# A change to a kernel

A Trainium2 kernel in raw Bass. Each change is traced through the code before it is run; then its result is given, and at the end why.

## The inputs

From the reference program:

~~~python
kernel_name = 'mk_conv_preact_d2_conv_nchw64_7ad1c0'
_drawn_inputs = setup_inputs
def setup_inputs(seed: int = 0):
    np.random.seed(seed)
    _w = jnp.asarray
    def _rec_inputs():
        import jax
        import jax.numpy as jnp
        _gk = jax.random.key(seed)
        x = -7.109e-05 + 0.9999 * jax.random.normal(jax.random.fold_in(_gk, 1), (16, 64, 256, 256), jnp.float32)
        return x
    x = _rec_inputs()
    def _L0_conv_setup():
        import jax, jax.numpy as jnp
        import numpy as np
        N_HEADS = 4
        key = jax.random.key(seed)
        k1, k2, k3 = jax.random.split(key, 3)
        x = jax.random.normal(k1, (16, 64, 256, 256), dtype=jnp.float32)
        weight_re = jax.random.normal(k2, (4, 16, 16, 32, 17), dtype=jnp.float32) * 0.01
        weight_im = jax.random.normal(k3, (4, 16, 16, 32, 17), dtype=jnp.float32) * 0.01
        bias = jnp.zeros((64, 1, 1), dtype=jnp.float32)
        return {'x': x, 'weight_re': weight_re, 'weight_im': weight_im, 'bias': bias}
    _L0_conv_all = _L0_conv_setup()
    _L0_conv_in = {k: v for k, v in _L0_conv_all.items() if k in ('weight_re', 'weight_im', 'bias', )}
    del _L0_conv_all
    def _L1_conv_setup():
        import jax, jax.numpy as jnp
        import numpy as np
        M_PER_GROUP = 16
        EPS = 0.001
        key = jax.random.key(seed)
        x = jax.random.normal(key, (32, 64, 64, 256), dtype=jnp.float32)
        return {'x': x}
    _L1_conv_all = _L1_conv_setup()
    _L1_conv_in = {k: v for k, v in _L1_conv_all.items() if k in ()}
    del _L1_conv_all
    return {
        "x": x,
        "L0_conv_weight_re": _L0_conv_in["weight_re"],
        "L0_conv_weight_im": _L0_conv_in["weight_im"],
        "L0_conv_bias": _L0_conv_in["bias"],
    }
def setup_inputs(seed=0):
    import zlib
    import numpy as np
    out = dict(_drawn_inputs(seed))
    spreads = {'L0_conv_bias': (0.0, 0.1)}
    factors = {'L0_conv_weight_re': 8.0, 'L0_conv_weight_im': 8.0}
    for name, (base, spread) in spreads.items():
        noise = np.random.default_rng([zlib.crc32(name.encode()), seed]).standard_normal(out[name].shape)
        drawn = base * np.exp(spread * noise) if base else spread * noise
        out[name] = jnp.asarray(drawn.astype(out[name].dtype))
    for name, factor in factors.items():
        out[name] = (out[name] * factor).astype(out[name].dtype)
    return out
~~~

## The kernel

This version passes the check below. Parts that the changes do not touch are left out, as marked.

~~~python
import concourse.bass as bass
from concourse import mybir
from contextlib import ExitStack
import numpy as np
P = 128
HEADS, HC = 4, 16
PAIRS = HC // 2
H = W = 256
KX, KY = 32, 17
KH, KW = 2 * KX, 2 * KY
KG, KA = 4, 8
AREA = H * W
GROUP = 2 * AREA
M = 16
BL = 32
EPS_GN, EPS_W = 1e-5, 1e-3
RW = PAIRS * KY
COLS = dict(hc=2 * KH, ew=2 * KW, hb=2 * H, e0=W, e1=W, rot=P, fold=KW + 1, eye=P, eye32=2 * BL, dc=1, hk=1, hh=1,
            sgn=1, dcrow=1, pick=PAIRS, weigh=KW, ones=P, mean=P)
def columns():
    at, out = 0, {}
    for name, n in COLS.items():
        out[name] = (at, at + n)
        at += n
    return out, at
def tables():
    where, n = columns()
    t = np.zeros((P, n), np.float64)
    def put(name, a, rows=slice(0, P)):
        t[rows, where[name][0]:where[name][1]] = a.reshape(a.shape[0], -1)
    th = 2 * np.pi / H
    hk = np.concatenate([np.cos(th * np.outer(np.arange(KX), np.arange(H))),
                         np.sin(th * np.outer(np.arange(KX), np.arange(H)))])
    wj = np.concatenate([np.cos(th * np.outer(np.arange(KY), np.arange(W))),
                         np.sin(th * np.outer(np.arange(KY), np.arange(W)))])
    cj = np.tile(np.where(np.arange(KY) == 0, 1.0, 2.0), 2) / AREA
    cj[KY] = 0.0
    put("hc", hk.T.reshape(2, P, KH).transpose(1, 0, 2))
    put("ew", wj.T.reshape(2, P, KW).transpose(1, 0, 2))
    hb = np.zeros((2, KH, 2, H))
    hb[0, :, 0], hb[1, :, 1] = hk, hk
    put("hb", hb.reshape(P, 2 * H))
    put("e0", cj[:, None] * wj, slice(0, KW))
    put("e1", cj[:, None] * wj, slice(1, KW + 1))
    rot = np.zeros((P, P))
    for c in range(2):
        for k in range(KX):
            rot[KH * c + KX + k, KH * c + k] = -1.0
            rot[KH * c + k, KH * c + KX + k] = 1.0
    put("rot", rot)
    fold = np.zeros((P, KW + 1))
    fold[np.arange(KW + 1), np.arange(KW + 1)] = 1.0
    fold[KH + np.arange(KW + 1), np.arange(KW + 1)] = 1.0
    put("fold", fold)
    put("eye", np.eye(P))
    put("eye32", np.tile(np.eye(BL), (P // BL, 2)))
    dc = np.zeros((P, 1))
    dc[[0, KH]] = 1.0
    put("dc", dc)
    norm = np.tile(np.concatenate([[H], np.full(KX - 1, H / 2), [0], np.full(KX - 1, H / 2)]), 2)[:, None]
    put("hk", norm / (2 * H))
    put("hh", norm / 2)
    put("sgn", np.tile(np.repeat([-1.0, 1.0], HC), KG)[:, None])
    rows = np.arange(P)
    put("dcrow", np.where(rows < HC, -float(AREA), 0.0)[:, None])
    put("pick", (rows[:, None] // 2 % PAIRS == np.arange(PAIRS)).astype(float))
    put("weigh", np.tile(2 * cj, (P, 1)))
    put("ones", np.ones((P, P)))
    put("mean", np.repeat(dc, P, 1) / GROUP)
    return t.astype(np.float32)
class Chain:
    def __init__(self, eng, sem):
        self.eng, self.sem, self.n, self.i, self.k, self.n0 = eng, sem, 0, None, 0, 0
    def value(self):
        return self.n if self.i is None else self.i * self.k + self.n
    def __call__(self, ins):
        ins.then_inc(self.sem, 1)
        self.n += 1
        self.eng.wait_ge(self.sem, self.value())
    def enter(self, i, k):
        self.i, self.k, self.n0 = i, k, self.n
    def leave(self, trips):
        assert self.n - self.n0 == self.k, (self.n, self.n0, self.k)
        self.n, self.i = self.n0 + self.k * trips, None
def whiten_kernel(nc, x, w_re, w_im, bias, table, out):
    f32 = mybir.dt.float32
    ALU, ACT, AX = mybir.AluOpType, mybir.ActivationFunctionType, mybir.AxisListType
    B = x.shape[0]
    NU, NP = B * HEADS, B * HEADS * PAIRS
    ROWS = B * HEADS * HC * H
    DENOM = ROWS - 1.0
    where, ncols = columns()
    ds = bass.ds
    x_v = x.rearrange("b c (t p) w -> p (b c) t w", p=P)
    out_v = out.rearrange("b c (t p) w -> p (b c) t w", p=P)
    xh_d = nc.dram_tensor("xh_d", (NU, P, PAIRS, W), f32, kind="Internal").ap()
    gram_d = nc.dram_tensor("gram_d", (NU, P, PAIRS * 2 * BL), f32, kind="Internal").ap()
    spec_d = nc.dram_tensor("spec_d", (2, PAIRS, 2, NU, KX, KY), f32, kind="Internal").ap()
    conv_d = nc.dram_tensor("conv_d", (HEADS, B, 2, 2, KX, PAIRS, KY), f32, kind="Internal").ap()
    cov_d = nc.dram_tensor("cov_d", (P, 2, BL), f32, kind="Internal").ap()
    inv_d = nc.dram_tensor("inv_d", (2 * W // BL, M, M), f32, kind="Internal").ap()
    ctx = ExitStack()
    with ctx:
        def sb(name, shape):
            return ctx.enter_context(nc.sbuf_tensor(name, shape, f32))
        def sem(name):
            return ctx.enter_context(nc.semaphore(name))
        bank = [ctx.enter_context(nc.psum_tensor(f"bank{i}", [P, 512], f32)) for i in range(8)]
        tab = sb("tab", [P, ncols])
        reg1 = sb("reg1", [P, NP * KW])
        reg2 = sb("reg2", [P, max(NP * KW, 3 * 4352 + 2 * B * 136)])
        reg3 = sb("reg3", [P, max(NP * KY, 8192 + 512)])
        def T(name, rows=P):
            a, b = where[name]
            return tab[0:rows, a:b]
        def cut(reg, at, *shape):
            n = int(np.prod(shape))
            v = reg[:, at:at + n]
            if len(shape) > 1:
                names = [f"d{i}" for i in range(len(shape))]
                v = v.rearrange(f"p ({' '.join(names)}) -> p {' '.join(names)}",
                                **{k: s for k, s in zip(names[1:], shape[1:])})
            return v, at + n
        hc = T("hc").rearrange("p (t k) -> p t k", t=2)
        ew = T("ew").rearrange("p (t j) -> p t j", t=2)
        D, _ = cut(reg1, 0, NP, KW)
        C, _ = cut(reg2, 0, NP, KW)
# ... lines 128 to 130 left out
        x_in, _ = cut(reg3, 0, 16, 2, W)
        CTf, _ = cut(reg3, 0, NP, KY)
        CT = CTf.rearrange("p (b h c) k -> p b h c k", h=HEADS, c=PAIRS)
# ... lines 134 to 137 left out
        x_re, _ = cut(reg3, 0, 16, 2, W)
        xh = sb("xh", [P, PAIRS, W])
        psu = sb("psu", [P, PAIRS, KY])
# ... lines 141 to 143 left out
        ssq_part = sb("ssq_part", [P, NP])
        flat = lambda t: t.rearrange("p a b -> p (a b)")
        xh_f, xht_f, gmask_f = flat(xh[:, :, :]), xht[:, :, :, :].rearrange("p a b c -> p (a b c)"), flat(gmask[:, :, :])
        root_in, root_out, r0 = (xh_f[:, i * NP:i * NP + NP] for i in range(3))
        aug = xh_f[0:M, 3 * 512:4 * 512].rearrange("p (a b) -> p a b", a=M)
        step_ = xht_f[0:M, :].rearrange("p (a b) -> p a b", a=M)
        pick = gmask_f[:, 0:NP].rearrange("p (u n) -> p u n", n=PAIRS)
        m0_row, r0_row = xht_f[:, 0:NU], xht_f[:, NU:2 * NU]
        sneg = xht_f[0:1, 0:W]
        work = gmask_f[:, 0:15 * KW].rearrange("p (a b) -> p a b", b=KW)
        inv = gmask_f[0:M, 0:M * M].rearrange("p (a b) -> p a b", a=M)
        m0, ssq, tmp = sb("m0", [P, NP]), sb("ssq", [P, NP]), sb("tmp", [P, NP])
        m1, r1, r1sq = m0, ssq, ssq_part
# ... lines 157 to 160 left out
        R = R[0:KW + 1]
        qt, qtp = sb("qt", [KW, KW + 1]), sb("qtp", [KW, P])
        cov, covg = sb("cov", [P, 2 * BL]), sb("covg", [P, 2 * BL])
        fac = sb("fac", [M, M])
        whit, msum, mwhit = sb("whit", [P, 2, P]), sb("msum", [P, 2, P]), sb("mwhit", [P, W])
        o_sb, a = cut(reg1, 0, 4, 4, W) if NP >= 256 else cut(sb("o_buf", [P, 4096]), 0, 4, 4, W)
        big = reg1 if NP >= 256 else sb("p2_buf", [P, 5120])
        a = a if NP >= 256 else 0
        v_sb, a = cut(big, a, 2, 512)
        xt_sb, a = cut(big, a, 2, 2, 512)
        wr, a = cut(big, a, 2, 2, P)
        wp, a = cut(big, a, 2, 2, P)
        cs, a = cut(big, a, 4, KW)
        names = """tab_in beta_in beta_zero
            x_in0 x_in1 x_in2 x_in3 x_used0 x_used1 x_used2 x_used3 gram_mm gram_copied xh_mm xh_copied xt_mm xt_copied d_mm d_copied
            xh_out0 xh_out1 gram_out diag_done dve_chain act_chain pool_chain pe_chain
# ... lines 177 to 179 left out
            crs_in0 crs_in1 gram_in0 gram_in1 cr_ready q_mm q_read gram_used
            qacc_ready qt_mm qt_ready r_mm r_ready cov_mm cov_ready cov_stored aug_in inv_ready inv_stored whit_zero whit_in
            ms_mm ms_ready mw_mm mw_ready
            cs_ready w_scaled w_ready x_re_in0 x_re_in1 x_re_in2 x_re_in3 v_mm v_copied xt2_mm xt2_copied o_mm o_ready x_re_used0 x_re_used1 x_re_used2 x_re_used3
            out_stored0 out_stored1 out_stored2 out_stored3""".split()
        HEAD = dict(sync=dict(ps_stored=1),
                    tensor=dict(x_used0=1, x_used1=1, x_used2=1, x_used3=1, q_mm=2, v_mm=4, xt2_mm=4, o_mm=4,
                                x_re_used0=1, x_re_used1=1, x_re_used2=1, x_re_used3=1),
                    scalar=dict(xh_copied=2, gram_copied=2, rot2_act=1, xt2_copied=2, v_copied=2, xh_out0=1,
                                xh_out1=1, gram_out=1, out_stored0=1, out_stored1=1, out_stored2=1, out_stored3=1),
                    vector=dict(xt_copied=2, d_copied=1, diag_done=1, rot_read=1, q_read=2, o_ready=4),
                    gpsimd=dict(gram_used=2, w_ready=2))
        START = {name: k for starts in HEAD.values() for name, k in starts.items()}
        S = {n: sem(n) for n in names}
        def nth(name, n):
            return S[name], START.get(name, 0) + n
        def head_start(eng, which):
            for name, k in HEAD[which].items():
                eng.sem_inc(S[name], k)
        block = ctx.enter_context(nc.Block())
        @block.sync
        def _(sp):
            head_start(sp, "sync")
            sp.dma_start(tab[:, :], table).then_inc(S["tab_in"], 16)
            sp.wait_ge(*nth("beta_zero", 1))
            for c in range(2):
                sp.dma_start(beta[KH * c:KH * c + 1, :],
                             bias.rearrange("(n c) a b -> c (n a b)", c=2)[c:c + 1, :],
                             allow_slow_non_contiguous=True).then_inc(S["beta_in"], 16)
            def loads(u):
                for j in range(4):
                    sp.wait_ge(*nth(f"x_used{j}", u))
                    sp.dma_start(x_in[:, 4 * j:4 * j + 4], x_v[:, ds(u * HC + 4 * j, 4)]).then_inc(S[f"x_in{j}"], 16)
            def spectra_out(u):
                sp.wait_ge(*nth("rot_read", u + 1))
                for c in range(2):
                    for s in range(2):
                        row = KH * c + KX * s
                        sp.dma_start(spec_d[s, :, c, ds(u, 1)].rearrange("n u k y -> k (n u) y"),
                                     psu[row:row + KX]).then_inc(S["ps_stored"], 16)
            loads(0)
            with sp.Fori(1, NU) as u:
                loads(u)
                spectra_out(u - 1)
            spectra_out(NU - 1)
            for n in ("xh_out0", "xh_out1", "gram_out"):
                sp.wait_ge(*nth(n, 16 * NU))
            sp.wait_ge(*nth("ps_stored", 16 * 4 * NU))
            for h in range(HEADS + 1):
                if h < HEADS:
# ... lines 230 to 252 left out
                    sp.dma_start(CT[:, :, h - 1].rearrange("p b c k -> p b (c k)"),
                                 conv_d[h - 1].rearrange("b c r k n y -> (c r k) b (n y)")).then_inc(S["conv_in"], 16)
            sp.wait_ge(*nth("c_ready", 1))
            with sp.Fori(0, NU // 2) as t:
                for e in range(2):
                    sp.wait_ge(*nth("q_mm", t * 2 + e - 1))
                    sp.wait_ge(*nth("gram_used", t * 2 + e - 1))
# ... lines 260 to 278 left out
            for half in range(2):
                for s in range(2):
                    for q in range(4):
                        g = 8 * half + 4 * s + q
                        row = BL * q + M * s
                        sp.dma_start(whit[row:row + M, half, row:row + M], inv_d[g]).then_inc(S["whit_in"], 16)
            sp.wait_ge(*nth("ms_ready", 1))
            def load(t, j):
                sp.dma_start(x_re[:, 2 * j:2 * j + 2], x_v[:, ds(t * 8 + 2 * j, 2)]).then_inc(S[f"x_re_in{j}"], 16)
            def store(t, j):
                sp.wait_ge(*nth("o_ready", t * 8 + 2 * j + 2))
                sp.dma_start(out_v[:, ds(t * 8 + 2 * j, 2)],
                             o_sb[:, j].rearrange("p (c r) w -> p c r w", c=2)).then_inc(S[f"out_stored{j}"], 16)
            for j in range(4):
                load(0, j)
# ... lines 294 to 300 left out
            for j in range(4):
                sp.wait_ge(*nth(f"out_stored{j}", 16 * (NP // 4)))
        @block.tensor
        def _(pe):
            head_start(pe, "tensor")
            mm = nc.tensor.matmul
            pe.wait_ge(*nth("tab_in", 16))
            one = dict(start=True, stop=True)
            def products(u, q):
                if q % 2 == 0:
                    pe.wait_ge(*nth(f"x_in{q // 2}", u * 16 + 16))
                    pe.wait_ge(*nth("gram_copied", u * 4 + q // 2 - 1))
                for half in range(2):
                    for c in range(2):
# ... lines 315 to 319 left out
                if q % 2 == 1:
                    ins.then_inc(S["gram_mm"], 1)
                pe.wait_ge(*nth("xh_copied", u * PAIRS + q - 1))
                for t in range(2):
                    for c in range(2):
# ... lines 325 to 327 left out
            def transposes(u, q):
                pe.wait_ge(*nth("xt_copied", u * PAIRS + q - 1))
                pe.wait_ge(*nth("xh_copied", u * PAIRS + q + 1))
                for half in range(2):
                    ins = mm(bank[4 + q % 2][:, P * half:P * half + P], xh[:, q, P * half:P * half + P], T("eye"),
                             start=half == 0, stop=True, is_transpose=True, skip_group_check=True)
                ins.then_inc(S["xt_mm"], 1)
# ... lines 335 to 345 left out
            def turned(u):
                pe.wait_ge(*nth("d_copied", u + 1))
                pe.wait_ge(*nth("rot_read", u))
                mm(bank[7][:, 0:PAIRS * KY].rearrange("p (n y) -> p n y", y=KY), T("rot"),
                   D[:, ds(u * PAIRS, PAIRS), KY:KW], **one).then_inc(S["rot_mm"], 1)
            def unit(u, first=False):
                for q in range(PAIRS):
                    products(u, q)
                    if q >= 1:
                        transposes(u, q - 1)
                    elif not first:
                        transposes(u - 1, PAIRS - 1)
                    if q >= 2:
                        spectrum(u, q - 2)
                    elif not first:
                        spectrum(u - 1, PAIRS - 2 + q)
                    if q == 4 and not first:
                        turned(u - 1)
# ... lines 364 to 371 left out
            mm(bank[0][:, 0:NP], T("mean"), D[:, :, 0], **one).then_inc(S["stat_mm"], 1)
            mm(bank[1][:, 0:NP], T("ones"), ssq_part[:, :], **one).then_inc(S["stat_mm"], 1)
            for h in range(HEADS):
                pe.wait_ge(*nth("signed", h + 1))
# ... lines 376 to 389 left out
            with pe.Fori(0, NP // 32) as t:
                for e in range(2):
                    pe.wait_ge(*nth("rot2_act", t * 2))
                    mm(bank[2 + e][:, 0:16 * KY], T("rot"),
                       CTf[:, ds(t * 32 + 16 * e, 16)].rearrange("p n y -> p (n y)"), **one).then_inc(S["rot2_mm"], 1)
            pe.wait_ge(*nth("c_ready", 1))
            mm(bank[0][:, 0:NP], T("mean"), C[:, :, 0], **one).then_inc(S["m1_mm"], 1)
            pe.wait_ge(*nth("var_ready", 1))
            mm(bank[1][:, 0:NP], T("ones"), tmp[:, :], **one).then_inc(S["var_mm"], 1)
            with pe.Fori(0, NU // 2) as t:
                for e in range(2):
                    pe.wait_ge(*nth(f"crs_in{e}", t * 16 + 16))
                    pe.wait_ge(*nth("cr_ready", t * 2 + e + 1))
                    pe.wait_ge(*nth("q_read", t * 2 + e - 1))
                    for q in range(PAIRS):
                        c = q % 2
# ... lines 406 to 408 left out
            pe.wait_ge(*nth("qacc_ready", 1))
            nc.tensor.transpose(bank[0][0:KW, 0:P], qacc[:, W:W + KW], T("eye")).then_inc(S["qt_mm"], 1)
            pe.wait_ge(*nth("qt_ready", 1))
            mm(bank[1][0:KW + 1, 0:W], T("fold"), qacc[:, 0:W], start=True, stop=False)
            mm(bank[1][0:KW + 1, 0:W], qt[:, :], T("e0", KW), start=False, stop=True).then_inc(S["r_mm"], 1)
            pe.wait_ge(*nth("r_ready", 1))
            for half in range(2):
# ... lines 416 to 434 left out
            pe.wait_ge(*nth("mw_ready", 1))
            def expand(t, q):
                pe.wait_ge(*nth("cs_ready", t * 4 + q + 1))
                pe.wait_ge(*nth("v_copied", t * 4 + q - 1))
                mm(bank[q % 2][0:KW, :], cs[:, q], T("hb"), **one).then_inc(S["v_mm"], 1)
            def turn(t, q):
                pe.wait_ge(*nth(f"x_re_in{q}", t * 16 + 16))
                for half in range(2):
                    pe.wait_ge(*nth("xt2_copied", t * 8 + 2 * q + half - 1))
                    for c in range(2):
                        for r in range(2):
                            mm(bank[2 + half][:, H * c + P * r:H * c + P * r + P],
                               x_re[:, 2 * q + c, r, P * half:P * half + P], T("eye"), start=c == 0 and r == 0,
                               stop=False, is_transpose=True, skip_group_check=True)
                    pe.wait_ge(*nth("v_copied", t * 4 + q + 1))
                    mm(bank[2 + half][:, :], T("e0", KW)[:, P * half:P * half + P], v_sb[0:KW, q % 2],
                       start=False, stop=True, skip_group_check=True).then_inc(S["xt2_mm"], 1)
            def whitened(t, q):
                e = q % 2
                pe.wait_ge(*nth("w_ready", t * 4 + q + 1))
                pe.wait_ge(*nth("xt2_copied", t * 8 + 2 * q + 2))
                for c in range(2):
                    pe.wait_ge(*nth("o_ready", t * 8 + 2 * q + c - 3))
                    for r in range(2):
                        for half in range(2):
                            ins = mm(bank[4 + 2 * e + c][:, W * r + P * half:W * r + P * half + P],
                                     xt_sb[:, e, half, H * c + P * r:H * c + P * r + P], wp[:, e, half],
                                     start=r == 0 and half == 0, stop=True, skip_group_check=True)
                            if c == 0 and r == 0 and half == 0:
                                ins.then_inc(S[f"x_re_used{q}"], 1)
                    ins.then_inc(S["o_mm"], 1)
            def four(t, first=False, last=False):
                for q in range(4):
                    turn(t, q)
                    if q < 3:
                        expand(t, q + 1)
                    elif not last:
                        expand(t + 1, 0)
                    if q >= 1:
                        whitened(t, q - 1)
                    elif not first:
                        whitened(t - 1, 3)
            expand(0, 0)
            four(0, first=True)
            with pe.Fori(1, NP // 4 - 1) as t:
                four(t)
            four(NP // 4 - 1, last=True)
            whitened(NP // 4 - 1, 3)
        def root(act, n, a):
            act.wait_ge(*nth("root_wanted", n))
            nc.scalar.activation(root_out[0:a.shape[0], 0:a.shape[1]], a, ACT.Sqrt).then_inc(S["root_done"], 1)
        @block.scalar
        def _(act):
            head_start(act, "scalar")
            copy = lambda o, i, **k: nc.scalar.activation(o, i, ACT.Copy, **k)
            with act.Fori(0, NU) as u:
                for q in range(PAIRS):
                    if q % 4 == 0:
                        act.wait_ge(*nth(f"xh_out{q // 4}", u * 16))
                    act.wait_ge(*nth("xh_mm", u * PAIRS + q + 1))
                    copy(xh[:, q], bank[2 + q % 2][:, 0:W]).then_inc(S["xh_copied"], 1)
                    if q % 2 == 1:
                        j = q // 2
                        if j == 0:
                            act.wait_ge(*nth("gram_out", u * 16))
                            act.wait_ge(*nth("diag_done", u))
                        act.wait_ge(*nth("gram_mm", u * 4 + j + 1))
                        for i in range(4):
                            r = slice(BL * i, BL * i + BL)
                            ins = copy(gram[r, 2 * j:2 * j + 2].rearrange("p n (f b) -> p (n f) b", f=2),
                                       bank[j % 2][r, :].rearrange("p (n b) -> p n b", b=P)[:, :, BL * i:BL * i + BL])
                        ins.then_inc(S["gram_copied"], 1)
                    if q % 4 == 3:
                        j = q // 4
                        act.wait_ge(*nth("xh_copied", u * PAIRS + q + 1))
                        act.dma_start(xh_d[ds(u, 1), :, 4 * j:4 * j + 4].rearrange("u p a w -> (u p) a w"),
                                      xh[:, 4 * j:4 * j + 4]).then_inc(S[f"xh_out{j}"], 16)
                act.wait_ge(*nth("gram_copied", u * 4 + 4))
                act.dma_start(gram_d[ds(u, 1)].rearrange("u p a -> (u p) a"),
                              flat(gram[:, :, :])).then_inc(S["gram_out"], 16)
            root(act, 1, root_in[:, :])
            for h in range(HEADS):
                if h >= 1:
                    act.wait_ge(*nth("conv_stored", h * (16 * 2 * KG)))
                for a in range(KA):
                    for part, (y0, y1) in enumerate(((0, 9), (9, KY))):
                        act.wait_ge(*nth("mode_mm", h * 2 * KA + 2 * a + part + 1))
                        for g in range(2):
                            ins = copy(modes_out[32 * g:32 * g + B, :, a, :, y0:y1],
# ... lines 524 to 526 left out
            with act.Fori(0, NP // 32) as t:
                for e in range(2):
                    act.wait_ge(*nth("rot2_mm", t * 2 + e + 1))
                    copy(C[:, ds(t * 32 + 16 * e, 16), KY:KW],
                         bank[2 + e][:, 0:16 * KY].rearrange("p (n y) -> p n y", y=KY),
                         scale=-1.0).then_inc(S["rot2_act"], 1)
            root(act, 2, root_in[:, :])
            act.wait_ge(*nth("qt_mm", 1))
            copy(qtp[:, :], bank[0][0:KW, 0:P]).then_inc(S["act_chain"], 1)
            act.wait_ge(*nth("ms_mm", 1))
            copy(msum[:, :, :].rearrange("p a b -> p (a b)"), bank[3][:, 0:W]).then_inc(S["ms_ready"], 1)
            root(act, 3, root_in[0:M, 0:M])
            act.wait_ge(*nth("mw_mm", 1))
            copy(mwhit[:, :], bank[4][:, 0:W], scale=1.0 / ROWS).then_inc(S["mw_ready"], 1)
            def scaled(t, q):
                act.wait_ge(*nth("w_ready", t * 4 + q - 1))
                copy(wr[:, q % 2].rearrange("p a b -> p (a b)"), flat(whit[:, :, :]),
                     scale=r1[:, ds(t * 4 + q, 1)]).then_inc(S["w_scaled"], 1)
            def expanded(t, q):
                act.wait_ge(*nth("v_mm", t * 4 + q + 1))
                act.wait_ge(*nth("xt2_mm", t * 8 + 2 * q - 2))
                copy(v_sb[0:KW, q % 2], bank[q % 2][0:KW, :]).then_inc(S["v_copied"], 1)
            def four(t, last=False):
                for q in range(4):
                    act.wait_ge(*nth("o_mm", t * 8 + 2 * q - 2))
                    for half in range(2):
                        act.wait_ge(*nth("xt2_mm", t * 8 + 2 * q + half + 1))
                        copy(xt_sb[:, q % 2, half], bank[2 + half][:, :]).then_inc(S["xt2_copied"], 1)
                    if not (last and q == 3):
                        n, m = (t, q + 1) if q < 3 else (t + 1, 0)
                        expanded(n, m)
                        scaled(n, m)
            scaled(0, 0)
            expanded(0, 0)
            with act.Fori(0, NP // 4 - 1) as t:
                four(t)
            four(NP // 4 - 1, last=True)
        @block.gpsimd
        def _(pool):
            head_start(pool, "gpsimd")
            pch = Chain(pool, S["pool_chain"])
            pch(nc.gpsimd.memset(beta[:, :], 0.0))
            pool.sem_inc(S["beta_zero"], 1)
            pch(nc.gpsimd.memset(whit[:, :, :], 0.0))
            pool.sem_inc(S["whit_zero"], 1)
            pool.wait_ge(*nth("r1_ready", 1))
            pch(nc.gpsimd.memset(gacc, 0.0))
            pch.enter(None, 0)
            with pool.Fori(0, NU // 2) as t:
                pch.enter(t, 4)
                for e in range(2):
                    pool.wait_ge(*nth(f"gram_in{e}", t * 16 + 16))
                    g3 = lambda a: a.rearrange("p (n b) -> p n b", b=2 * BL)
                    pch(nc.gpsimd.tensor_tensor(
                        out=g3(gram_w), in0=g3(gram_in[:, e]),
                        in1=r1sq[:, ds((t * 2 + e) * PAIRS, PAIRS)].unsqueeze(2).to_broadcast([P, PAIRS, 2 * BL]),
                        op=ALU.mult))
                    pch(nc.gpsimd.tensor_tensor(out=gacc, in0=gacc, in1=gram_w, op=ALU.add))
                    pool.sem_inc(S["gram_used"], 1)
            pch.leave(NU // 2)
            pool.wait_ge(*nth("mw_ready", 1))
            with pool.Fori(0, NP // 4) as t:
                for q in range(4):
                    e = q % 2
                    pool.wait_ge(*nth("v_mm", t * 4 + q - 3))
                    nc.gpsimd.tensor_copy(cs[:, q], C[:, ds(t * 4 + q, 1)].rearrange("p a b -> p (a b)")
                                          ).then_inc(S["cs_ready"], 1)
                    pool.wait_ge(*nth("w_scaled", t * 4 + q + 1))
                    pool.wait_ge(*nth("o_mm", t * 8 + 2 * q - 2))
                    nc.gpsimd.tensor_tensor(out=wp[:, e], in0=wr[:, e],
                                            in1=T("eye").unsqueeze(1).to_broadcast([P, 2, P]),
                                            op=ALU.add).then_inc(S["w_ready"], 1)
        @block.vector
        def _(dve):
            head_start(dve, "vector")
            v = nc.vector
            ch = Chain(dve, S["dve_chain"])
            def inverse_root(n, r, a):
                dve.sem_inc(S["root_wanted"], 1)
                dve.wait_ge(*nth("root_done", n))
                t = root_out[0:a.shape[0], 0:a.shape[1]]
                ch(v.reciprocal(r, t))
                ch(v.tensor_tensor(out=t, in0=r, in1=r, op=ALU.mult))
                ch(v.tensor_tensor(out=t, in0=t, in1=a, op=ALU.mult))
                ch(v.tensor_scalar(t, t, -0.5, 1.5, ALU.mult, ALU.add))
                ch(v.tensor_tensor(out=r, in0=r, in1=t, op=ALU.mult))
            dve.wait_ge(*nth("tab_in", 16))
            def unit(u, first=False):
                for q in range(PAIRS):
                    dve.wait_ge(*nth("xt_mm", u * PAIRS + q + 1))
                    v.tensor_copy(xht[:, q % 2].rearrange("p a b -> p (a b)"),
                                  bank[4 + q % 2][:, 0:W]).then_inc(S["xt_copied"], 1)
                    if q == 5 and not first:
                        turned(u - 1)
                dve.wait_ge(*nth("d_mm", u + 1))
                v.tensor_copy(D[:, ds(u * PAIRS, PAIRS)].rearrange("p a b -> p (a b)"),
                              bank[6][:, 0:PAIRS * KW]).then_inc(S["d_copied"], 1)
                dve.wait_ge(*nth("gram_copied", u * 4 + 4))
                ch(v.tensor_tensor(out=gmask[:, :, :], in0=gram[:, :, :],
                                   in1=T("eye32").unsqueeze(1).to_broadcast([P, PAIRS, 2 * BL]), op=ALU.mult))
                ch(v.tensor_reduce(out=ssq_part[:, ds(u * PAIRS, PAIRS)], in_=gmask[:, :, :], axis=AX.X, op=ALU.add))
                dve.sem_inc(S["diag_done"], 1)
            def turned(u):
                dve.wait_ge(*nth("rot_mm", u + 1))
                dve.wait_ge(*nth("ps_stored", 64 * u))
                v.tensor_tensor(out=psu[:, :, :], in0=bank[7][:, 0:PAIRS * KY].rearrange("p (n y) -> p n y", y=KY),
                                in1=D[:, ds(u * PAIRS, PAIRS), 0:KY], op=ALU.add).then_inc(S["rot_read"], 1)
            unit(0, first=True)
            with dve.Fori(1, NU) as u:
# ... lines 636 to 638 left out
            turned(NU - 1)
            dve.wait_ge(*nth("d_copied", NU))
            dve.sem_inc(S["spectra_ready"], 1)
            for n in ("xh_out0", "xh_out1", "gram_out"):
# ... lines 643 to 690 left out
            ch(v.tensor_scalar(tmp[:, :], m1[:, :], T("dc"), -float(AREA), ALU.mult, ALU.mult))
# ... lines 692 to 696 left out
                ch(v.scalar_tensor_tensor(out=wk, in0=C[:, s], scalar=T("hk"), in1=D[:, s], op0=ALU.mult, op1=ALU.add))
# ... lines 698 to 714 left out
                    ch(v.tensor_scalar(crs[:, e, :, W:W + KW], C[:, n], T("hh"), None, ALU.mult))
                    ch(v.tensor_tensor(out=cr[:, e, :, 1:KW + 1], in0=C[:, n],
                                       in1=r1sq[:, n].unsqueeze(2).to_broadcast([P, PAIRS, KW]), op=ALU.mult))
                    ch(v.tensor_scalar(cr[:, e, :, 0], r1[:, n], T("dc"), None, ALU.mult))
# ... lines 719 to 722 left out
                    dve.sem_inc(S["q_read"], 1)
# ... lines 724 to 739 left out
            ch(v.scalar_tensor_tensor(out=cov[:, :], in0=T("eye32"), scalar=EPS_W / DENOM, in1=cov[:, :],
                                      op0=ALU.mult, op1=ALU.add))
# ... lines 742 to 756 left out
                               in1=fac[:, :].unsqueeze(1).to_broadcast([M, M, M]), op=ALU.mult))
            dve.sem_inc(S["inv_ready"], 1)
            dve.wait_ge(*nth("mw_ready", 1))
            with dve.Fori(0, NP // 4) as t:
                for q in range(4):
                    e = q % 2
                    dve.wait_ge(*nth(f"out_stored{q}", t * 16))
                    for c in range(2):
                        dve.wait_ge(*nth("o_mm", t * 8 + 2 * q + c + 1))
                        v.scalar_tensor_tensor(
                            out=o_sb[:, q, 2 * c:2 * c + 2],
                            in0=bank[4 + 2 * e + c][:, :].rearrange("p (r w) -> p r w", r=2),
                            scalar=m1[:, ds(t * 4 + q, 1)],
                            in1=mwhit[:, :].unsqueeze(1).to_broadcast([P, 2, W]),
                            op0=ALU.add, op1=ALU.subtract).then_inc(S["o_ready"], 1)
_INS = ["x", "L0_conv_weight_re", "L0_conv_weight_im", "L0_conv_bias"]
def kernel(**inputs):
    import concourse.bacc as _bacc
    from concourse.bass_utils import run_bass_kernel_spmd as _run
    nc = _bacc.Bacc("TRN2", target_bir_lowering=False, num_devices=1)
    arrays, args = {}, []
    for name in _INS:
        a = np.ascontiguousarray(inputs[name])
        arrays[f"in_{name}_dram"] = a
        args.append(nc.dram_tensor(f"in_{name}_dram", a.shape, mybir.dt.from_np(a.dtype), kind="ExternalInput").ap())
    table = tables()
    arrays["table_dram"] = table
    args.append(nc.dram_tensor("table_dram", table.shape, mybir.dt.float32, kind="ExternalInput").ap())
    shape = tuple(inputs["x"].shape)
    args.append(nc.dram_tensor("out_0_dram", shape, mybir.dt.float32, kind="ExternalOutput").ap())
    whiten_kernel(nc, *args)
    r = _run(nc, [arrays], core_ids=[0])
    return r.results[0]["out_0_dram"]
~~~

## The check

Each version is built for the chip and then run in the instruction-level simulator with its race detector on. The run must end, and the outputs must be finite and agree with the reference within bounds. A version can fail by a data race, a semaphore race, a deadlock, NaN or inf, wrong values, a read of memory that it has not written, or a refusal by the build. The simulator fills memory that was never written with NaN and refuses most reads of bytes that still belong to an earlier tile.

## Change 1, to the kernel above

~~~diff
--- before.py
+++ after.py
@@ -15,7 +15,7 @@
 BL = 32
 EPS_GN, EPS_W = 1e-5, 1e-3
 RW = PAIRS * KY
-COLS = dict(hc=2 * KH, ew=2 * KW, hb=2 * H, e0=W, e1=W, rot=P, fold=KW + 1, eye=P, eye32=2 * BL, dc=1, hk=1, hh=1,
+COLS = dict(cut1=1, cut2=1, hc=2 * KH, ew=2 * KW, hb=2 * H, e0=W, e1=W, rot=P, fold=KW + 1, eye=P, eye32=2 * BL, dc=1, hk=1, hh=1,
             sgn=1, dcrow=1, pick=PAIRS, weigh=KW, ones=P, mean=P)
 def columns():
     at, out = 0, {}
@@ -23,6 +23,14 @@
         out[name] = (at, at + n)
         at += n
     return out, at
+def parts(a):
+    out = []
+    for _ in range(3):
+        bits = a.astype(np.float32).view(np.uint32).astype(np.uint64)
+        high = ((bits + 0x7FFF + ((bits >> 16) & 1)) & 0xFFFF0000).astype(np.uint32).view(np.float32)
+        out.append(high)
+        a = a.astype(np.float32) - high
+    return out
 def tables():
     where, n = columns()
     t = np.zeros((P, n), np.float64)
@@ -66,8 +74,14 @@
     put("pick", (rows[:, None] // 2 % PAIRS == np.arange(PAIRS)).astype(float))
     put("weigh", np.tile(2 * cj, (P, 1)))
     put("ones", np.ones((P, P)))
+    put("cut1", np.repeat([0.0, -1.0, -1.0], KW)[:, None], slice(0, 3 * KW))
+    put("cut2", np.repeat([0.0, 0.0, -1.0], KW)[:, None], slice(0, 3 * KW))
     put("mean", np.repeat(dc, P, 1) / GROUP)
-    return t.astype(np.float32)
+    e = parts(cj[:, None] * wj)
+    y = np.zeros((P, 2, W), np.float32)
+    y[0:3 * KW, 0] = np.concatenate([e[0], e[0], e[0]])
+    y[0:3 * KW, 1] = np.concatenate([e[1], e[2], e[1]])
+    return np.concatenate([t.astype(np.float32), y.reshape(P, 2 * W)], 1)
 class Chain:
     def __init__(self, eng, sem):
         self.eng, self.sem, self.n, self.i, self.k, self.n0 = eng, sem, 0, None, 0, 0
@@ -83,7 +97,7 @@
         assert self.n - self.n0 == self.k, (self.n, self.n0, self.k)
         self.n, self.i = self.n0 + self.k * trips, None
 def whiten_kernel(nc, x, w_re, w_im, bias, table, out):
-    f32 = mybir.dt.float32
+    f32, bf16 = mybir.dt.float32, mybir.dt.bfloat16
     ALU, ACT, AX = mybir.AluOpType, mybir.ActivationFunctionType, mybir.AxisListType
     B = x.shape[0]
     NU, NP = B * HEADS, B * HEADS * PAIRS
@@ -144,11 +158,13 @@
         ssq_part = sb("ssq_part", [P, NP])
         flat = lambda t: t.rearrange("p a b -> p (a b)")
         xh_f, xht_f, gmask_f = flat(xh[:, :, :]), xht[:, :, :, :].rearrange("p a b c -> p (a b c)"), flat(gmask[:, :, :])
-        root_in, root_out, r0 = (xh_f[:, i * NP:i * NP + NP] for i in range(3))
+        root_in, root_out = (xh_f[:, i * NP:i * NP + NP] for i in range(2))
+        r0 = xh_f[:, 2 * 512:2 * 512 + NP]
         aug = xh_f[0:M, 3 * 512:4 * 512].rearrange("p (a b) -> p a b", a=M)
         step_ = xht_f[0:M, :].rearrange("p (a b) -> p a b", a=M)
         pick = gmask_f[:, 0:NP].rearrange("p (u n) -> p u n", n=PAIRS)
         m0_row, r0_row = xht_f[:, 0:NU], xht_f[:, NU:2 * NU]
+        ey_f = xh_f[:, 2 * 512:3 * 512]
         sneg = xht_f[0:1, 0:W]
         work = gmask_f[:, 0:15 * KW].rearrange("p (a b) -> p a b", b=KW)
         inv = gmask_f[0:M, 0:M * M].rearrange("p (a b) -> p a b", a=M)
@@ -163,14 +179,22 @@
         cov, covg = sb("cov", [P, 2 * BL]), sb("covg", [P, 2 * BL])
         fac = sb("fac", [M, M])
         whit, msum, mwhit = sb("whit", [P, 2, P]), sb("msum", [P, 2, P]), sb("mwhit", [P, W])
+        def half_words(a, n):
+            return a.bitcast(bf16).rearrange("p (n w) -> p n w", n=n)
         o_sb, a = cut(reg1, 0, 4, 4, W) if NP >= 256 else cut(sb("o_buf", [P, 4096]), 0, 4, 4, W)
-        big = reg1 if NP >= 256 else sb("p2_buf", [P, 5120])
+        big = reg1 if NP >= 256 else sb("p2_buf", [P, 7168])
         a = a if NP >= 256 else 0
-        v_sb, a = cut(big, a, 2, 512)
+        v_t, a = cut(big, a, 512)
+        v_h = half_words(big[:, a:a + 512], 2)
+        v_m = half_words(big[:, a + 512:a + 768], 1)
+        v_1 = half_words(big[:, a + 768:a + 1280], 2)
+        v_2 = half_words(big[:, a + 1280:a + 1792], 2)
+        ey = big[:, a + 1792:a + 2048].bitcast(bf16).rearrange("p (i w) -> p i w", i=2)
+        a += 2048
         xt_sb, a = cut(big, a, 2, 2, 512)
         wr, a = cut(big, a, 2, 2, P)
         wp, a = cut(big, a, 2, 2, P)
-        cs, a = cut(big, a, 4, KW)
+        cs, a = cut(big, a, 4, 3, KW)
         names = """tab_in beta_in beta_zero
             x_in0 x_in1 x_in2 x_in3 x_used0 x_used1 x_used2 x_used3 gram_mm gram_copied xh_mm xh_copied xt_mm xt_copied d_mm d_copied
             xh_out0 xh_out1 gram_out diag_done dve_chain act_chain pool_chain pe_chain
@@ -180,14 +204,14 @@
             crs_in0 crs_in1 gram_in0 gram_in1 cr_ready q_mm q_read gram_used
             qacc_ready qt_mm qt_ready r_mm r_ready cov_mm cov_ready cov_stored aug_in inv_ready inv_stored whit_zero whit_in
             ms_mm ms_ready mw_mm mw_ready
-            cs_ready w_scaled w_ready x_re_in0 x_re_in1 x_re_in2 x_re_in3 v_mm v_copied xt2_mm xt2_copied o_mm o_ready x_re_used0 x_re_used1 x_re_used2 x_re_used3
+            cs_ready w_scaled w_ready x_re_in0 x_re_in1 x_re_in2 x_re_in3 v_mm ey_in ey_ready v_high v_rest v_mid v_split xt2_mm xt2_copied o_mm o_ready x_re_used0 x_re_used1 x_re_used2 x_re_used3
             out_stored0 out_stored1 out_stored2 out_stored3""".split()
-        HEAD = dict(sync=dict(ps_stored=1),
+        HEAD = dict(sync={},
                     tensor=dict(x_used0=1, x_used1=1, x_used2=1, x_used3=1, q_mm=2, v_mm=4, xt2_mm=4, o_mm=4,
                                 x_re_used0=1, x_re_used1=1, x_re_used2=1, x_re_used3=1),
-                    scalar=dict(xh_copied=2, gram_copied=2, rot2_act=1, xt2_copied=2, v_copied=2, xh_out0=1,
+                    scalar=dict(ps_stored=1, xh_copied=2, gram_copied=2, rot2_act=1, xt2_copied=2, xh_out0=1,
                                 xh_out1=1, gram_out=1, out_stored0=1, out_stored1=1, out_stored2=1, out_stored3=1),
-                    vector=dict(xt_copied=2, d_copied=1, diag_done=1, rot_read=1, q_read=2, o_ready=4),
+                    vector=dict(v_split=2, xt_copied=2, d_copied=1, diag_done=1, rot_read=1, q_read=2, o_ready=4),
                     gpsimd=dict(gram_used=2, w_ready=2))
         START = {name: k for starts in HEAD.values() for name, k in starts.items()}
         S = {n: sem(n) for n in names}
@@ -200,7 +224,7 @@
         @block.sync
         def _(sp):
             head_start(sp, "sync")
-            sp.dma_start(tab[:, :], table).then_inc(S["tab_in"], 16)
+            sp.dma_start(tab[:, :], table[:, 0:ncols]).then_inc(S["tab_in"], 16)
             sp.wait_ge(*nth("beta_zero", 1))
             for c in range(2):
                 sp.dma_start(beta[KH * c:KH * c + 1, :],
@@ -210,18 +234,9 @@
                 for j in range(4):
                     sp.wait_ge(*nth(f"x_used{j}", u))
                     sp.dma_start(x_in[:, 4 * j:4 * j + 4], x_v[:, ds(u * HC + 4 * j, 4)]).then_inc(S[f"x_in{j}"], 16)
-            def spectra_out(u):
-                sp.wait_ge(*nth("rot_read", u + 1))
-                for c in range(2):
-                    for s in range(2):
-                        row = KH * c + KX * s
-                        sp.dma_start(spec_d[s, :, c, ds(u, 1)].rearrange("n u k y -> k (n u) y"),
-                                     psu[row:row + KX]).then_inc(S["ps_stored"], 16)
             loads(0)
             with sp.Fori(1, NU) as u:
                 loads(u)
-                spectra_out(u - 1)
-            spectra_out(NU - 1)
             for n in ("xh_out0", "xh_out1", "gram_out"):
                 sp.wait_ge(*nth(n, 16 * NU))
             sp.wait_ge(*nth("ps_stored", 16 * 4 * NU))
@@ -253,6 +268,7 @@
                     sp.dma_start(CT[:, :, h - 1].rearrange("p b c k -> p b (c k)"),
                                  conv_d[h - 1].rearrange("b c r k n y -> (c r k) b (n y)")).then_inc(S["conv_in"], 16)
             sp.wait_ge(*nth("c_ready", 1))
+            sp.dma_start(ey_f, table[:, ncols:ncols + 2 * W]).then_inc(S["ey_in"], 16)
             with sp.Fori(0, NU // 2) as t:
                 for e in range(2):
                     sp.wait_ge(*nth("q_mm", t * 2 + e - 1))
@@ -435,8 +451,9 @@
             pe.wait_ge(*nth("mw_ready", 1))
             def expand(t, q):
                 pe.wait_ge(*nth("cs_ready", t * 4 + q + 1))
-                pe.wait_ge(*nth("v_copied", t * 4 + q - 1))
-                mm(bank[q % 2][0:KW, :], cs[:, q], T("hb"), **one).then_inc(S["v_mm"], 1)
+                pe.wait_ge(*nth("v_split", t * 4 + q - 1))
+                mm(bank[q % 2][0:3 * KW, :], cs[:, q].rearrange("p a b -> p (a b)"), T("hb"),
+                   **one).then_inc(S["v_mm"], 1)
             def turn(t, q):
                 pe.wait_ge(*nth(f"x_re_in{q}", t * 16 + 16))
                 for half in range(2):
@@ -446,8 +463,11 @@
                             mm(bank[2 + half][:, H * c + P * r:H * c + P * r + P],
                                x_re[:, 2 * q + c, r, P * half:P * half + P], T("eye"), start=c == 0 and r == 0,
                                stop=False, is_transpose=True, skip_group_check=True)
-                    pe.wait_ge(*nth("v_copied", t * 4 + q + 1))
-                    mm(bank[2 + half][:, :], T("e0", KW)[:, P * half:P * half + P], v_sb[0:KW, q % 2],
+                    pe.wait_ge(*nth("v_split", t * 4 + q + 1))
+                    cols = slice(P * half, P * half + P)
+                    mm(bank[2 + half][:, :], ey[0:3 * KW, 0, cols], v_1[0:3 * KW, q % 2],
+                       start=False, stop=False, skip_group_check=True)
+                    mm(bank[2 + half][:, :], ey[0:3 * KW, 1, cols], v_2[0:3 * KW, q % 2],
                        start=False, stop=True, skip_group_check=True).then_inc(S["xt2_mm"], 1)
             def whitened(t, q):
                 e = q % 2
@@ -466,15 +486,17 @@
             def four(t, first=False, last=False):
                 for q in range(4):
                     turn(t, q)
-                    if q < 3:
-                        expand(t, q + 1)
+                    if q < 2:
+                        expand(t, q + 2)
                     elif not last:
-                        expand(t + 1, 0)
+                        expand(t + 1, q - 2)
                     if q >= 1:
                         whitened(t, q - 1)
                     elif not first:
                         whitened(t - 1, 3)
+            pe.wait_ge(*nth("ey_ready", 1))
             expand(0, 0)
+            expand(0, 1)
             four(0, first=True)
             with pe.Fori(1, NP // 4 - 1) as t:
                 four(t)
@@ -487,8 +509,17 @@
         def _(act):
             head_start(act, "scalar")
             copy = lambda o, i, **k: nc.scalar.activation(o, i, ACT.Copy, **k)
-            with act.Fori(0, NU) as u:
+            def spectra_out(u):
+                act.wait_ge(*nth("rot_read", u + 1))
+                for c in range(2):
+                    for s in range(2):
+                        row = KH * c + KX * s
+                        act.dma_start(spec_d[s, :, c, ds(u, 1)].rearrange("n u k y -> k (n u) y"),
+                                      psu[row:row + KX]).then_inc(S["ps_stored"], 16)
+            def unit(u, first=False):
                 for q in range(PAIRS):
+                    if q == 7 and not first:
+                        spectra_out(u - 1)
                     if q % 4 == 0:
                         act.wait_ge(*nth(f"xh_out{q // 4}", u * 16))
                     act.wait_ge(*nth("xh_mm", u * PAIRS + q + 1))
@@ -512,6 +543,10 @@
                 act.wait_ge(*nth("gram_copied", u * 4 + 4))
                 act.dma_start(gram_d[ds(u, 1)].rearrange("u p a -> (u p) a"),
                               flat(gram[:, :, :])).then_inc(S["gram_out"], 16)
+            unit(0, first=True)
+            with act.Fori(1, NU) as u:
+                unit(u)
+            spectra_out(NU - 1)
             root(act, 1, root_in[:, :])
             for h in range(HEADS):
                 if h >= 1:
@@ -542,22 +577,30 @@
                 act.wait_ge(*nth("w_ready", t * 4 + q - 1))
                 copy(wr[:, q % 2].rearrange("p a b -> p (a b)"), flat(whit[:, :, :]),
                      scale=r1[:, ds(t * 4 + q, 1)]).then_inc(S["w_scaled"], 1)
-            def expanded(t, q):
+            def high(t, q):
                 act.wait_ge(*nth("v_mm", t * 4 + q + 1))
-                act.wait_ge(*nth("xt2_mm", t * 8 + 2 * q - 2))
-                copy(v_sb[0:KW, q % 2], bank[q % 2][0:KW, :]).then_inc(S["v_copied"], 1)
+                act.wait_ge(*nth("v_split", t * 4 + q - 1))
+                copy(v_h[0:3 * KW, q % 2], bank[q % 2][0:3 * KW, :]).then_inc(S["v_high"], 1)
+            def middle(t, q):
+                act.wait_ge(*nth("v_rest", t * 4 + q + 1))
+                copy(v_m[0:3 * KW, 0], v_t[0:3 * KW, :]).then_inc(S["v_mid"], 1)
             def four(t, last=False):
                 for q in range(4):
                     act.wait_ge(*nth("o_mm", t * 8 + 2 * q - 2))
                     for half in range(2):
                         act.wait_ge(*nth("xt2_mm", t * 8 + 2 * q + half + 1))
                         copy(xt_sb[:, q % 2, half], bank[2 + half][:, :]).then_inc(S["xt2_copied"], 1)
+                    if not (last and q >= 2):
+                        n, m = (t, q + 2) if q < 2 else (t + 1, q - 2)
+                        high(n, m)
                     if not (last and q == 3):
-                        n, m = (t, q + 1) if q < 3 else (t + 1, 0)
-                        expanded(n, m)
-                        scaled(n, m)
+                        scaled(*((t, q + 1) if q < 3 else (t + 1, 0)))
+                    if not (last and q >= 2):
+                        middle(n, m)
             scaled(0, 0)
-            expanded(0, 0)
+            for q in range(2):
+                high(0, q)
+                middle(0, q)
             with act.Fori(0, NP // 4 - 1) as t:
                 four(t)
             four(NP // 4 - 1, last=True)
@@ -585,11 +628,13 @@
                     pool.sem_inc(S["gram_used"], 1)
             pch.leave(NU // 2)
             pool.wait_ge(*nth("mw_ready", 1))
+            pool.wait_ge(*nth("ey_in", 16))
+            nc.gpsimd.tensor_copy(ey.rearrange("p i w -> p (i w)"), ey_f).then_inc(S["ey_ready"], 1)
             with pool.Fori(0, NP // 4) as t:
                 for q in range(4):
                     e = q % 2
                     pool.wait_ge(*nth("v_mm", t * 4 + q - 3))
-                    nc.gpsimd.tensor_copy(cs[:, q], C[:, ds(t * 4 + q, 1)].rearrange("p a b -> p (a b)")
+                    nc.gpsimd.tensor_copy(cs[:, q], C[:, ds(t * 4 + q, 1)].to_broadcast([P, 3, KW])
                                           ).then_inc(S["cs_ready"], 1)
                     pool.wait_ge(*nth("w_scaled", t * 4 + q + 1))
                     pool.wait_ge(*nth("o_mm", t * 8 + 2 * q - 2))
@@ -757,18 +802,44 @@
                                in1=fac[:, :].unsqueeze(1).to_broadcast([M, M, M]), op=ALU.mult))
             dve.sem_inc(S["inv_ready"], 1)
             dve.wait_ge(*nth("mw_ready", 1))
-            with dve.Fori(0, NP // 4) as t:
+            def split(t, q):
+                e, r = q % 2, slice(0, 3 * KW)
+                n = t * 4 + q
+                dve.wait_ge(*nth("v_high", n + 1))
+                dve.wait_ge(*nth("v_mid", n))
+                v.scalar_tensor_tensor(out=v_t[r], in0=v_h[r, e], scalar=T("cut1", 3 * KW), in1=bank[e][r, :],
+                                       op0=ALU.mult, op1=ALU.add).then_inc(S["v_rest"], 1)
+                dve.wait_ge(*nth("xt2_mm", 2 * n - 2))
+                v.scalar_tensor_tensor(out=v_2[r, e], in0=v_h[r, e], scalar=T("cut2", 3 * KW), in1=bank[e][r, :],
+                                       op0=ALU.mult, op1=ALU.add)
+                dve.wait_ge(*nth("v_mid", n + 1))
+                v.scalar_tensor_tensor(out=v_1[r, e], in0=v_m[r, 0], scalar=T("cut2", 3 * KW), in1=v_t[r],
+                                       op0=ALU.mult, op1=ALU.add).then_inc(S["v_split"], 1)
+            def result(t, q):
+                dve.wait_ge(*nth(f"out_stored{q}", t * 16))
+                for c in range(2):
+                    dve.wait_ge(*nth("o_mm", t * 8 + 2 * q + c + 1))
+                    v.scalar_tensor_tensor(
+                        out=o_sb[:, q, 2 * c:2 * c + 2],
+                        in0=bank[4 + 2 * (q % 2) + c][:, :].rearrange("p (r w) -> p r w", r=2),
+                        scalar=m1[:, ds(t * 4 + q, 1)],
+                        in1=mwhit[:, :].unsqueeze(1).to_broadcast([P, 2, W]),
+                        op0=ALU.add, op1=ALU.subtract).then_inc(S["o_ready"], 1)
+            def four(t, first=False, last=False):
                 for q in range(4):
-                    e = q % 2
-                    dve.wait_ge(*nth(f"out_stored{q}", t * 16))
-                    for c in range(2):
-                        dve.wait_ge(*nth("o_mm", t * 8 + 2 * q + c + 1))
-                        v.scalar_tensor_tensor(
-                            out=o_sb[:, q, 2 * c:2 * c + 2],
-                            in0=bank[4 + 2 * e + c][:, :].rearrange("p (r w) -> p r w", r=2),
-                            scalar=m1[:, ds(t * 4 + q, 1)],
-                            in1=mwhit[:, :].unsqueeze(1).to_broadcast([P, 2, W]),
-                            op0=ALU.add, op1=ALU.subtract).then_inc(S["o_ready"], 1)
+                    if not (last and q >= 2):
+                        split(*((t, q + 2) if q < 2 else (t + 1, q - 2)))
+                    if q >= 1:
+                        result(t, q - 1)
+                    elif not first:
+                        result(t - 1, 3)
+            split(0, 0)
+            split(0, 1)
+            four(0, first=True)
+            with dve.Fori(1, NP // 4 - 1) as t:
+                four(t)
+            four(NP // 4 - 1, last=True)
+            result(NP // 4 - 1, 3)
 _INS = ["x", "L0_conv_weight_re", "L0_conv_weight_im", "L0_conv_bias"]
 def kernel(**inputs):
     import concourse.bacc as _bacc
~~~

### Trace

1. The diff in order.
- `COLS` gains `cut1`, `cut2` (1 column each, in front). `parts` is new; `tables` returns 512 extra columns.
- `r0` is now `xh_f[:, 1024:1024+NP]`; `ey_f` is `xh_f[:, 1024:1536]`.
- The phase 2 buffers in `big` become `v_t, v_h, v_m, v_1, v_2, ey`, and `cs` becomes `[4, 3, KW]`.
- `v_copied` is replaced by `ey_in ey_ready v_high v_rest v_mid v_split`; the head start of `ps_stored` moves to scalar, and `v_split=2` is on vector.
- `spectra_out` moves from sync to scalar, at `q == 7`. Sync loads `ey_f` after `c_ready`.
- Tensor: `expand` makes 102 rows and runs two pairs ahead; `turn` ends with two bf16 matmuls.
- Scalar: `high`, `middle`, and `scaled` placed between them. Pool: `ey` copy, broadcast `cs` copy. Vector: `split`, `result`.

2. Table values. `np.repeat([0,-1,-1], 34)[:, None]` is (102, 1) and goes into rows 0:102. Sync reads `table[:, 0:ncols]` into `tab`, so the widths agree. `parts` rounds to bf16 in uint64, so negative numbers do not overflow.

3. Arithmetic of the split. PSUM holds V three times. `v_t` is V, V-Vh, V-Vh. `v_m` is Vh, Vm, Vm. `v_1` is Vh, Vm, Vl. `v_2` is Vh, Vh, Vm. With `e0,e0,e0` and `e1,e2,e1` the products are e0(Vh+Vm+Vl) + e1Vh + e2Vh + e1Vm, a good fp32 substitute.

4. Space in `reg1`, NP = 512, 17408 words: `o_sb` to 4096, `v_t` to 4608, the new buffers to 6656, `xt_sb` to 8704, `wr` and `wp` to 9728, `cs` (408) to 10136. It fits. `r0` keeps its old address at NP = 512, and `aug` starts at 1536, past `ey_f`. The last read of `r0` is in omitted lines.

5. Operand legality. `scalar_tensor_tensor` takes `v_h` from SBUF and `bank[e]` from PSUM, one PSUM tensor only, all starting at partition 0. Both matmul operands in `turn` are bf16 with fp32 output. The fp32 transposes before them set the written bits, so the two matmuls accumulate.

6. Could moving `spectra_out` to scalar stall phase 1? At u = 1, q = 7, scalar waits for `rot_read` 1+1 = 2, from `turned(0)` on vector, after its q = 5 copy. That copy needs `transposes(1, 5)`, issued by PE in step q = 6 after `products(1, 6)`. Those need scalar copies only through q = 5 and `gram_copied` through j = 1. Scalar has issued all of these before q = 7. `turned(0)` waits for `ps_stored` 1, which is the head start. In the middle, `turned(u-1)` needs the stores through u-2, issued one unit earlier. After the loop `spectra_out(NU-1)` follows `turned(NU-1)`. No cycle is visible there.

7. Slot reuse in `split`. With n = 4t+q, `high` waits for `v_split` 2+n-1, so split n-2 is complete and both `v_h[e]` and `bank[e]` are free. `v_2` waits for `xt2_mm` 4+2n-2, both halves of turn n-2. `v_t` is overwritten after `v_mid` n, so `middle(n-1)` has read it. Vector's own previous read of `v_t` (last op of split n-1) is ordered by its strict FIFO queue alone, as the Trainium skill's PSUM page describes that queue; this is a write after a read, not the stale read-after-write case. `split(0, 0)` waits for `v_mid` 0, which holds trivially.

8. Startup of phase 2, run by hand. `v_mm` starts at 4, `v_split` at 2, `w_ready` at 2, `o_mm` at 4, `xt2_mm` at 4; `cs_ready`, `w_scaled`, `v_high`, `v_rest`, `v_mid` start at 0.
- Pool q = 0: `cs` 0 is written, `cs_ready` = 1. It waits for `w_scaled` 1, given by `scaled(0, 0)`, and writes `wp` 0.
- Pool q = 1: `cs` 1 is written, `cs_ready` = 2. It then executes `pool.wait_ge(*nth("w_scaled", t * 4 + q + 1))`, value 2.
- PE: `expand(0, 0)` and `expand(0, 1)` bring `v_mm` to 6.
- Scalar: `scaled(0, 0)`, then `high`/`middle` for 0 and 1. With vector's splits 0 and 1 these finish; `v_split` reaches 4.
- PE `turn(0, 0)` runs both halves, `xt2_mm` reaches 6, and scalar copies both.

9. Who gives `w_scaled` 2? Only `scaled(0, 1)`, issued by scalar in `four(0)` at q = 0. The new body puts `high(n, m)` before it, with (n, m) = (0, 2). That call starts with `act.wait_ge(*nth("v_mm", t * 4 + q + 1))`, value 4+3 = 7. So scalar needs the third expansion first.

10. Can the third expansion run? PE issues `expand(0, 2)` after `turn(0, 0)`, and it begins with `pe.wait_ge(*nth("cs_ready", t * 4 + q + 1))`, value 3. Pool writes `cs` 2 only in its q = 2 iteration, behind the `w_scaled` 2 wait of q = 1. Nothing else increments `cs_ready` or `w_scaled`, and neither has a head start. Pool waits for scalar, scalar for PE, PE for Pool.

11. Does another path loosen the ring? Vector is at `split(0, 2)`, waiting for `v_high` 3, also behind scalar's `high(0, 2)`. Sync's loads and stores feed none of the three semaphores. In the old order the lookahead was one: scalar needed expansion 1 before `scaled(0, 1)`, and Pool wrote `cs` 1 ahead of its `w_scaled` 2 wait. The lookahead grew to two without the `cs` copy moving ahead.

12. Weighing. The ring of step 10 closes in the first group of phase 2 on every schedule, because each wait is in program order on its own queue. The vector write after read on `v_t` is a weaker candidate, and bank reuse is covered by `v_split`. The forecast is a hang: scalar at `v_mm` 7, PE at `cs_ready` 3, Pool at `w_scaled` 2.

Verdict before the run: it deadlocks (chance of passing: 3 in 100).

### Result

The version failed with a data race.

~~~text
RaceCondition: Single-core race (core 0)
WRITE(reg1) without proper synchronization with prior op READ(reg1) which is DVE instruction #1414, but this WRITE is only synchronized with DVE instructions through #1412.
Prior Instruction I-5477 : DVE TensorScalarPtr wait:S[v_mid]>=1 out=[dt.bfloat16@reg1_set+10752:[[34816, 102], [1, 512]]] in=[dt.bfloat16@reg1_set+10240:[[34816, 102], [1, 512]], dt.float32@tab_set+1:[[1880, 102], [1, 1]], dt.float32@reg1_set+4096:[[17408, 102], [1, 512]]] op0=AluOpType.mult reverse0=False op1=AluOpType.add reverse1=False apply_transpose=False is_tensor_scalar_addr=False is_scalar_tensor_tensor=True is_tensor_tensor_scan=False negate_second_output=False  update:S[v_split]++1
Current Instruction I-5480 : DVE TensorScalarPtr wait:S[v_mid]>=1 out=[dt.float32@reg1_set+4096:[[17408, 102], [1, 512]]] in=[dt.bfloat16@reg1_set+9728:[[34816, 102], [1, 512]], dt.float32@tab_set:[[1880, 102], [1, 1]], dt.float32@bank1_set:[[512, 102], [1, 512]]] op0=AluOpType.mult reverse0=False op1=AluOpType.add reverse1=False apply_transpose=False is_tensor_scalar_addr=False is_scalar_tensor_tensor=True is_tensor_tensor_scan=False negate_second_output=False  update:S[v_rest]++1
~~~

## Trying a fix

The message says DVE #1414, the last operation of `split(0, 0)`, reads `v_t` at `reg1` word 4096 and the first operation of `split(0, 1)` writes it, synchronized only through #1412. `v_mid` 1 proves only that `middle(0, 0)` read it; queue order, on which step 7 relied, is not accepted. Change 1's single `v_t` brought this. Waiting for `v_split` 2+n supplies the missing completion.

Steps 9 and 10 hold as well: the ring they name lies behind the race. Moving `scaled` alone falls short: `expand(0, 3)` precedes `whitened(0, 0)`, yet `cs` 3 waits behind Pool's q = 2 wait for `o_mm` 6. Pool must copy `cs` n+1 before `wp` n, keeping the two-pair lookahead.

~~~diff
--- before.py
+++ after.py
@@ -631,10 +631,13 @@
             pool.wait_ge(*nth("ey_in", 16))
             nc.gpsimd.tensor_copy(ey.rearrange("p i w -> p (i w)"), ey_f).then_inc(S["ey_ready"], 1)
-            with pool.Fori(0, NP // 4) as t:
+            def spread(t, q):
+                pool.wait_ge(*nth("v_mm", t * 4 + q - 3))
+                nc.gpsimd.tensor_copy(cs[:, q], C[:, ds(t * 4 + q, 1)].to_broadcast([P, 3, KW])
+                                      ).then_inc(S["cs_ready"], 1)
+            def four(t, last=False):
                 for q in range(4):
                     e = q % 2
-                    pool.wait_ge(*nth("v_mm", t * 4 + q - 3))
-                    nc.gpsimd.tensor_copy(cs[:, q], C[:, ds(t * 4 + q, 1)].to_broadcast([P, 3, KW])
-                                          ).then_inc(S["cs_ready"], 1)
+                    if not (last and q == 3):
+                        spread(*((t, q + 1) if q < 3 else (t + 1, 0)))
                     pool.wait_ge(*nth("w_scaled", t * 4 + q + 1))
                     pool.wait_ge(*nth("o_mm", t * 8 + 2 * q - 2))
@@ -642,4 +645,8 @@
                                             in1=T("eye").unsqueeze(1).to_broadcast([P, 2, P]),
                                             op=ALU.add).then_inc(S["w_ready"], 1)
+            spread(0, 0)
+            with pool.Fori(0, NP // 4 - 1) as t:
+                four(t)
+            four(NP // 4 - 1, last=True)
         @block.vector
         def _(dve):
@@ -808,4 +815,5 @@
                 dve.wait_ge(*nth("v_high", n + 1))
                 dve.wait_ge(*nth("v_mid", n))
+                dve.wait_ge(*nth("v_split", n))
                 v.scalar_tensor_tensor(out=v_t[r], in0=v_h[r, e], scalar=T("cut1", 3 * KW), in1=bank[e][r, :],
                                        op0=ALU.mult, op1=ALU.add).then_inc(S["v_rest"], 1)
~~~

The wait for `v_split` 2+n demands exactly splits 0 to n-1, and the head start satisfies n = 0. Pool reaches `cs` n+2 after `wp` n, which needs `scaled` n and `whitened` n-2, both earlier than PE's step n. The copies still total NP, and the four `cs` slots keep their `v_mm` guard. The remaining risk is a later race or reuse in left-out lines, such as `ey_f`; the printed queues otherwise show no ring. Chance of passing: 82 in 100.

The patched version passed the check.

The run confirms that both edits together pass the check; neither was run alone, the ring was never reported, and nothing was run on a chip. The wait on `v_split` cures the reported fault and gives up only overlap between one split's last operation and the next split's first. The `v_mid` n wait kept beside it is redundant, since that last operation already waited for it. PE's lookahead of two pairs stays.

## Why change 1 failed

The rule comes from the message: program order on vector alone does not order a write after a read, so the last reader's completion must be waited for. Before the change `v_sb` had two halves, written by scalar and read by PE, and `expanded` waited for the `xt2_mm` of the last turn on the same half.

On a chip the harm is unclear. The Trainium skill, in its VectorE page, says that a next operation which is not held starts earlier and that DRAIN does not make a same-engine read-after-write safe; here both operations stream forward over `v_t`.

The trace in hindsight. Step 7 found the exact pair and closed it with "is ordered by its strict FIFO queue alone". It took a place earlier in the queue for completion, though strict FIFO does not show that the earlier operation has finished when the next one starts. The printed `Chain` waits after each instruction that is passed to it, and `split` does not use it. Step 12 then called the pair "a weaker candidate".

The ranking was wrong too. `split(0, 1)` stands before `four(0, first=True)`, so vector reaches the race without needing anything from the ring in step 10.

That ring holds on recount, but no run shows it, as the race stopped the run first. The patched version does not have it: `spread` lets Pool write `cs` 2 in its q = 1 iteration, before the `w_scaled` 2 wait, so `expand(0, 2)` can run and `high` may stay ahead of `scaled`.

To carry over. When a single scratch buffer such as `v_t` is reused by successive operations of one engine, look for a wait on the completion of its last reader, or an explicit drain between them; a semaphore relayed through another engine proves nothing later than what that engine had itself learned from its waits. Rank faults by where each queue first meets them: a race that needs nothing from a ring can be reported before the ring closes.
